# A change to a kernel

A Trainium2 kernel in raw Bass. Each change is traced through the code before it is run; then its result is given, and at the end why.

## The inputs

From the reference program:

~~~python
kernel_name = 'mk_adj_ffn_d1_adj_r2_f91e2a'
~~~

The reference program's inputs, by name, type and shape:

~~~text
x: float32 [64, 128, 384]
adj: float32 [64, 128, 128]
L0_gnn_Wq: float32 [384, 384]
L0_gnn_Wk: float32 [384, 384]
L0_gnn_Wv: float32 [384, 384]
L0_gnn_bv: float32 [384]
L0_gnn_Wo: float32 [384, 384]
L0_gnn_bo: float32 [384]
L0_ffn_router_w: float32 [4, 384]
L0_ffn_router_b: float32 [4]
L0_ffn_w1: float32 [4, 384, 768]
L0_ffn_b1: float32 [4, 768]
L0_ffn_w2: float32 [4, 768, 384]
L0_ffn_b2: float32 [4, 384]
L0_ffn_ln_g: float32 [384]
L0_ffn_ln_b: float32 [384]
~~~

## The kernel

This version passes the check below. Parts that the changes do not touch are left out, as marked.

~~~python
import math
from contextlib import ExitStack
import concourse.bass as bass
from concourse import mybir
F32 = mybir.dt.float32
F32R = mybir.dt.float32r
I32 = mybir.dt.int32
ALU = mybir.AluOpType
ACT = mybir.ActivationFunctionType
AX = mybir.AxisListType
P = 128
BANK = 512
EPS = 1e-5
LOWEST = -3.4028234e38
HIGHEST = 3.4028234e38
# ... lines 16 to 18 left out
def reached(engine, semaphore, count):
    if not isinstance(count, int) or count > 0:
        engine.wait_ge(semaphore, count)
def gnn_moe_kernel(nc, x, adj, Wq, Wk, Wv, bv, Wo, bo, router_w, router_b, w1, b1, w2, b2, ln_g, ln_b, out):
    B, N, D = x.shape
    E, _, F = w1.shape
    HEAD = 32
    HEADS = D // HEAD
    DC = D // P
    FC = F // P
    QUAD = P // HEAD
    PAIRS = B // 2
    K = 2
    SCALE = float(D) ** -0.5
    PTC = HEADS * N // BANK
    HPB = BANK // N
    HALF = F // 2
    FOLDS = 3
    ROUTED = B // 2
    PIECES = E * FC
    FIRST = 5
    FOLDED = N >> FOLDS
    assert FC == 2 * DC and HALF == D and N == P and D % P == 0 and F % P == 0 and HALF <= BANK and B % 4 == 0 and QUAD * DC == HEADS
# ... lines 42 to 48 stand in the diff
        def ps(name, shape, dt=F32):
            return ctx.enter_context(nc.psum_tensor(name, shape, dt))
        def sem(name):
            return ctx.enter_context(nc.semaphore(name))
        ident = sb("ident", [P, P])
# ... lines 54 to 65 left out
        w1_lo = sb("w1_lo", [P, E, DC, F], F32R)
# ... lines 67 to 94 stand in the diff
            if g == 1:
                fold = sb("fold", [P, HEADS, N // 2], F32, s1)
            prob.append(sb(f"prob{g}", [P, HEADS, N], F32, s1))
        pt = [sb(f"pt{c}", [P, BANK], F32, s1) for c in range(PTC)]
# ... lines 99 to 115 stand in the diff
        e_less = sb("e_less", [P, E], F32, s1)
        logit = sb("logit", [P, ROUTED, E], F32, s1)
        hit = sb("hit", [P, ROUTED, E], F32, s1)
# ... lines 119 to 133 left out
        b1_wide = sb("b1_wide", [P, E, 2, HALF])
        ut_in = [sb(f"ut_in{m}", [P, 2, DC, N], F32R) for m in range(2)]
# ... lines 136 to 144 left out
        xz.append(sb("xz2", [P, 2, D]))
        lng_wide = sb("lng_wide", [P, D])
        lnb_wide = sb("lnb_wide", [P, D])
# ... lines 148 to 162 stand in the diff
        wt_mm, wt_hi_done, wt_lo_done = sem("wt_mm"), sem("wt_hi_done"), sem("wt_lo_done")
# ... lines 164 to 166 left out
        xu_stored = [[sem(f"xu_stored{p}{g}") for g in range(2)] for p in range(2)]
        ut_stored = [sem(f"ut_stored{g}") for g in range(2)]
# ... lines 169 to 175 stand in the diff
        pad_done, guard_done, inv12_done, inv_done = sem("pad_done"), sem("guard_done"), sem("inv12_done"), sem("inv_done")
        pt_mm, pt_act, pt_vec = sem("pt_mm"), sem("pt_act"), sem("pt_vec")
        in_mm, inv_taken = sem("in_mm"), sem("inv_taken")
        o_mm, ot_done, ot_hi_done, ot_lo_done = sem("o_mm"), sem("ot_done"), sem("ot_hi_done"), sem("ot_lo_done")
# ... lines 180 to 186 stand in the diff
        piece_hi, piece_lo = sem("piece_hi"), sem("piece_lo")
        hi_stored = [sem(f"hi_stored{p}") for p in range(3)]
        lo_stored = [sem(f"lo_stored{p}") for p in range(3)]
        b1_loaded, b2_loaded, ln_loaded = sem("b1_loaded"), sem("b2_loaded"), sem("ln_loaded")
        xz_loaded = [sem(f"xz_loaded{m}") for m in range(4)]
        ut_loaded = [sem(f"ut_loaded{m}") for m in range(2)]
# ... lines 193 to 200 left out
        gate_copied, y_mm = sem("gate_copied"), sem("y_mm")
# ... lines 202 to 218 stand in the diff
            engine.wait_ge(routed, 2)
# ... lines 220 to 235 left out
        def graph(b, ahead):
            return not isinstance(b, int) or 0 <= b + ahead < B
        def flat(v):
            return v.rearrange("p c n -> p (c n)")
# ... lines 240 to 247 left out
        def _(sp):
            def load_x(t):
                sp.dma_start(x_in[t % 2][:], x[2 * t:2 * t + 2].rearrange("g n d -> n g d")).then_inc(x_loaded[t % 2], 16)
            def load_residual(t):
                sp.dma_start(xu[t % 2][:, :, 0, :], x[2 * t:2 * t + 2].rearrange("g n d -> n g d")).then_inc(xu_loaded[t % 2], 16)
# ... lines 253 to 277 left out
            def store_piece(j):
# ... lines 279 to 282 left out
                else:
                    e, c = (j - PIECES) // FC, (j - PIECES) % FC
# ... lines 285 to 308 stand in the diff
                n = h - 3
# ... lines 310 to 321 stand in the diff
            for g in range(2):
                for p in range(2):
                    sp.wait_ge(xu_stored[p][g], 16 * (B // 4))
                sp.wait_ge(ut_stored[g], 16 * (B // 2))
# ... lines 326 to 363 left out
        def _(pe):
            def split_product(acc, lhs, rhs, start=True, stop=True):
                terms = [(a, b, c) for c in range(len(lhs)) for a, b in ((0, 0), (0, 1), (1, 0))]
                for n, (a, b, c) in enumerate(terms):
                    last = nc.tensor.matmul(acc, lhs[c][a], rhs[c][b], start=start and n == 0,
                                            stop=stop and n == len(terms) - 1)
                return last
            def transpose_weights(m):
                pe.wait_ge(w_loaded[m], 16)
                for dc in range(DC):
                    n = m * DC + dc
                    if n >= 4:
                        pe.wait_ge(wt_lo_done, n - 3)
                    for oc in range(DC):
                        last = nc.tensor.transpose(bank[n % 4][:, oc * P:(oc + 1) * P],
# ... lines 379 to 423 stand in the diff
            def transpose_probs(n, c):
                reached(pe, exp_done, HEADS * n + HPB * (c + 1))
                reached(pe, max_done, QUAD * min(n + 2, B))
# ... lines 427 to 430 left out
                for i in range(HPB):
                    last = nc.tensor.transpose(bank[c][:, i * N:(i + 1) * N], prob[n % 2][:, c * HPB + i, :], ident[:])
# ... lines 433 to 439 stand in the diff
                last.then_inc(in_mm, 1)
            def attend(n):
                p, g = slot(n), n % 2
# ... lines 443 to 449 stand in the diff
                        hh, head = r * DC + c, QUAD * c + r
                        last = nc.tensor.matmul(bank[4][HEAD * r:HEAD * (r + 1), c * N:(c + 1) * N], v_sb[p][g][:, head * HEAD:(head + 1) * HEAD],
                                                pt[hh // HPB][:, (hh % HPB) * N:(hh % HPB + 1) * N], start=True, stop=True)
                last.then_inc(o_mm, 1)
            def transpose_u(n):
# ... lines 455 to 467 stand in the diff
            def logits(half):
# ... lines 469 to 474 left out
                last.then_inc(logit_mm, 1)
            def choice(b, k):
                i = b * K + k
                cell = expert[0:1].rearrange("p b k -> p (b k)")
                cell = cell[:, i:i + 1] if isinstance(i, int) else cell[:, bass.ds(i, 1)]
# ... lines 480 to 486 stand in the diff
                        pe.wait_ge((v_done, x1_done)[s], B)
                    if isinstance(i, int) and i == 3 and s == 0:
# ... lines 489 to 492 left out
                last.then_inc(h_mm, 1)
            pe.wait_ge(ident_ready, 2)
            transpose_weights(0)
            for h in STEPS:
                if h == 0:
# ... lines 498 to 505 stand in the diff
                    pe.wait_ge(piece_lo, PIECES)
# ... lines 507 to 514 left out
                    transpose_probs(h - 1, 1)
# ... lines 516 to 540 stand in the diff
                if last_job(b, k):
# ... lines 542 to 567 left out
            def expert_step(b, m, lap):
                for k in range(K):
# ... lines 570 to 577 left out
                    if graph(b, 0) and not ahead:
                        first_layer(b, k, m, lap, first_e)
                    if isinstance(b, int) and (b, k) == (1, 0):
# ... lines 581 to 587 stand in the diff
        def _(act):
            def round_weights(m):
                for n in range(m * DC, (m + 1) * DC):
                    act.wait_ge(wt_mm, n + 1)
                    nc.scalar.activation(wt_hi[m][:, n % DC, :], bank[n % 4][:, 0:D], ACT.Copy).then_inc(wt_hi_done, 1)
            def round_o(n):
                g = n % 2
                reached(act, ot_done, n + 1)
                reached(act, wo_mm, n - 1)
# ... lines 597 to 605 stand in the diff
                    reached(act, max_done, QUAD * n + r + 1)
# ... lines 607 to 609 left out
                    for c in range(DC):
                        hh, head = r * DC + c, QUAD * c + r
                        nc.scalar.activation(prob[g][:, hh, :], att[g][:, head, :], ACT.Exp, bias=neg_max[g][:, head:head + 1], scale=-1.0,
                                             accum_out=row_sum[g][:, head:head + 1]).then_inc(exp_done, 1)
            def normalise_x1(n):
                p, g = slot(n), n % 2
# ... lines 616 to 636 stand in the diff
                nc.scalar.activation(flat(inv_t[:]), bank[5][:, 0:D], ACT.Copy).then_inc(inv_taken, 1)
            def normalise_x(n):
                g = n % 2
                reached(act, rs1_ready, n + 1)
                reached(act, xt_mm, n - 1)
                nc.scalar.activation(xn[g][:], x_in[slot(n)][:, g, :], ACT.Identity, bias=shift1[g][:], scale=rs1[g][:]).then_inc(xn_done, 1)
            def round_piece(j):
# ... lines 644 to 649 left out
                nc.scalar.activation(rounded, raw_piece.bitcast(F32), ACT.Copy).then_inc(piece_hi, 1)
            def load_w1_hi(e):
                act.dma_start(w1_hi[:, e].bitcast(F32), w1h_dram[e]).then_inc(w1h_loaded, 16)
            def load_w2(first, last):
# ... lines 654 to 702 stand in the diff
            def choice(b, k):
# ... lines 704 to 707 left out
            def activate(b, k, e):
# ... lines 709 to 715 left out
                with act.Else():
# ... lines 717 to 724 left out
                    with act.Else():
# ... lines 726 to 728 left out
                        act.sem_inc(tanh_done, 2)
# ... lines 730 to 746 stand in the diff
                if h == B - 4:
                    tanh_of_gap(0)
                if has(h):
                    exps(h, (0, 1))
# ... lines 751 to 784 stand in the diff
                if h == B - 1:
# ... lines 786 to 805 left out
            def expert_step(b, m, lap):
                for k in range(K):
# ... lines 808 to 815 left out
                    if k == 1 and graph(b, 0):
# ... lines 817 to 822 stand in the diff
            nc.gpsimd.memset(ident[:], 0.0).then_inc(ident_ready, 1)
# ... lines 824 to 842 left out
            def root1(n):
                g = n % 2
                reached(pool, mv1_ready, n + 1)
                reached(pool, xn_done, n - 1)
                nc.gpsimd.tensor_scalar(rs1[g][:], mv1[g][:, 1:2], EPS, None, ALU.add).then_inc(rs1_eps, 1)
                pool.wait_ge(rs1_eps, n + 1)
                nc.gpsimd.tensor_tensor(rs1[g][:], rs1[g][:], neg_half[:], ALU.pow).then_inc(rs1_root, 1)
                pool.wait_ge(rs1_root, n + 1)
                nc.gpsimd.tensor_scalar(shift1[g][:], mv1[g][:, 0:1], rs1[g][:], -1.0, ALU.mult, ALU.mult).then_inc(rs1_ready, 1)
# ... lines 852 to 879 left out
            def add_output_bias(n):
                p, g = slot(n), n % 2
                reached(pool, xu_loaded[p], 16 * (pair(n) // 2 + 1))
                nc.gpsimd.tensor_tensor(xu[p][:, g, 0, :], xu[p][:, g, 0, :], bo_wide[:], ALU.add).then_inc(xbo_done, 1)
            for h in STEPS:
                if 0 <= h - 2 < B - 2:
# ... lines 886 to 901 stand in the diff
# ... lines 902 to 915 left out
        def _(dve):
# ... lines 917 to 921 left out
            def add_bias_and_max(n, quadrants):
                p, g = slot(n), n % 2
                for r in quadrants:
# ... lines 925 to 930 left out
                    for c in range(DC):
                        head = QUAD * c + r
                        last = nc.vector.tensor_tensor_reduce(out=att[g][:, head, :], in0=bank[r][:, c * N:(c + 1) * N], in1=adj_in[p][:, g, :],
                                                              scale=-1.0, scalar=HIGHEST, op0=ALU.add, op1=ALU.min,
# ... lines 935 to 944 stand in the diff
# ... lines 945 to 963 left out
            def take_probs(n):
# ... lines 965 to 974 stand in the diff
                reached(dve, rs1_ready, n - 1)
                nc.vector.bn_stats(st1[g][:], x_in[p][:, g, :]).then_inc(st1_done, 1)
# ... lines 977 to 982 stand in the diff
                reached(dve, o_mm, n + 1)
                reached(dve, inv_taken, n + 1)
                reached(dve, ot_lo_done, n - 1)
                nc.vector.tensor_tensor(flat(ot[g][:]), bank[4][:, 0:D], flat(inv_t[:]), ALU.mult).then_inc(ot_done, 1)
# ... lines 987 to 992 left out
            def take_v(n):
                if n == 0:
                    dve.wait_ge(bv_loaded, 16)
                reached(dve, v_mm, n + 1)
                nc.vector.tensor_tensor(v_sb[slot(n)][n % 2][:], bank[7][:, 0:D], bv_wide[:], ALU.add).then_inc(v_done, 1)
            def rest_of_piece(j):
# ... lines 999 to 1004 stand in the diff
# ... lines 1005 to 1064 left out
            def route_first_half(step):
# ... lines 1066 to 1076 left out
                    route_factors()
# ... lines 1078 to 1094 stand in the diff
                    dve.wait_ge(routed, 1)
                    dve.wait_ge(o_mm, B)
                    dve.wait_ge(b1_loaded, 16)
# ... lines 1098 to 1101 left out
                if has(h - 2):
# ... lines 1103 to 1113 stand in the diff
                if piece(h) is not None:
                    rest_of_piece(piece(h))
# ... lines 1116 to 1123 stand in the diff
                    route_logits(0)
# ... lines 1125 to 1138 left out
            def add_output_bias(b, k, m, lap, e):
                i = b * K + k
                col = (m * K + k) % 4
                z = xz[m][:, 1, :]
                reached(dve, xz_loaded[m], 16 * (lap + 1))
                reached(dve, gate_copied, i + 1)
                reached(dve, bias_done, i)
                nc.vector.scalar_tensor_tensor(out=z, in0=b2_wide[:].rearrange("p e d -> p (e d)")[:, bass.ds(e * D, D)],
                                               scalar=gate_col[:, col, 0:1], in1=z, op0=ALU.mult, op1=ALU.add).then_inc(bias_done, 1)
# ... lines 1148 to 1209 left out
            def expert_step(b, m, lap):
                for k in range(K):
# ... lines 1212 to 1234 left out
                    if k == 1 and graph(b, 0):
# ... lines 1236 to 1241 stand in the diff
def kernel(**inputs):
# ... lines 1243 to 1247 left out
    for name in _INS:
        a = np.ascontiguousarray(inputs[name])
        arrays[f"in_{name}"] = a
        args.append(nc.dram_tensor(f"in_{name}", a.shape, mybir.dt.from_np(a.dtype), kind="ExternalInput").ap())
# ... lines 1252 to 1255 left out
~~~

## The check

Each version is built for the chip and then run in the instruction-level simulator with its race detector on. The run must end, and the outputs must be finite and agree with the reference within bounds. A version can fail by a data race, a semaphore race, a deadlock, NaN or inf, wrong values, a read of memory that it has not written, or a refusal by the build. The simulator fills memory that was never written with NaN and refuses most reads of bytes that still belong to an earlier tile.

## Change 1, to the kernel above

~~~diff
--- before.py
+++ after.py
@@ -42,7 +42,7 @@
     xu_dram = nc.dram_tensor("xu_scratch", (B, N, 2, D), F32, kind="Internal").ap()
     w1h_dram = nc.dram_tensor("w1h_scratch", (E, P, DC, F), F32, kind="Internal").ap()
     w2_dram = nc.dram_tensor("w2_scratch", (P, 2, E, FC, D), F32, kind="Internal").ap()
-    ut_dram = nc.dram_tensor("ut_scratch", (B, P, 2, DC, N), F32, kind="Internal").ap()
+    ut_dram = nc.dram_tensor("ut_scratch", (B, P, DC, N), F32, kind="Internal").ap()
     with ExitStack() as ctx:
         def sb(name, shape, dt=F32, to=ctx):
             return to.enter_context(nc.sbuf_tensor(name, shape, dt))
@@ -67,28 +67,26 @@
         s1 = ExitStack()
         stage_hi = [sb(f"stage_hi{p}", [P, HALF], F32R, s1) for p in range(3)]
         stage_lo = [sb(f"stage_lo{p}", [P, D], F32R, s1) for p in range(3)]
+        raw = ExitStack()
+        w_raw = [sb(f"w_raw{m}", [P, DC, D], F32, raw) for m in range(4)]
+        raw.close()
+        sb("free", [P, 5376], F32, s1)
+        x_in = [sb(f"x_in{p}", [P, 2, D], F32, s1) for p in range(2)]
+        xt_hi = [sb(f"xt_hi{g}", [P, DC, N], F32R, s1) for g in range(2)]
+        xt_lo = [sb(f"xt_lo{g}", [P, DC, N], F32R, s1) for g in range(2)]
+        qk_nat = sb("qk_nat", [P, 2, D], F32, s1)
+        q_t = sb("q_t", [P, DC, N], F32, s1)
+        k_t = sb("k_t", [P, DC, N], F32, s1)
+        xn = [sb(f"xn{g}", [P, D], F32, s1) for g in range(2)]
+        v_sb = [[sb(f"v_sb{p}{g}", [P, D], F32, s1) for g in range(2)] for p in range(2)]
+        bv_wide = sb("bv_wide", [P, D], F32, s1)
+        bo_wide = sb("bo_wide", [P, D], F32, s1)
+        unused = sb("unused", [P, 256], F32, s1)
         wt_hi, wt_lo = [], []
         for m in range(3):
             wt_hi.append(sb(f"wt_hi{m}", [P, DC, D], F32R, s1))
             wt_lo.append(sb(f"wt_lo{m}", [P, DC, D], F32R, s1))
-        x_in = [sb(f"x_in{p}", [P, 2, D], F32, s1) for p in range(2)]
-        xt_hi = [sb("xt_hi0", [P, DC, 2 * N], F32R, s1)]
-        xt_lo = [sb("xt_lo0", [P, DC, 2 * N], F32R, s1)]
-        xn = [sb(f"xn{g}", [P, D], F32, s1) for g in range(2)]
-        v_sb = [[sb(f"v_sb{p}{g}", [P, D], F32, s1) for g in range(2)] for p in range(2)]
-        bv_wide = sb("bv_wide", [P, D], F32, s1)
-        bo_wide = sb("bo_wide", [P, D], F32, s1)
-        unused = sb("unused", [P, 1408], F32, s1)
-        q_t = [sb("q_t0", [P, DC, 2 * N], F32, s1)]
-        k_t = [sb("k_t0", [P, DC, 2 * N], F32, s1)]
-        xt_hi.append(sb("xt_hi1", [P, DC, 2 * N], F32R, s1))
-        xt_lo.append(sb("xt_lo1", [P, DC, 2 * N], F32R, s1))
         adj_in = [sb(f"adj_in{p}", [P, 2, N], F32, s1) for p in range(2)]
-        q_t.append(sb("q_t1", [P, DC, 2 * N], F32, s1))
-        k_t.append(sb("k_t1", [P, DC, 2 * N], F32, s1))
-        raw = ExitStack()
-        w_raw = [sb(f"w_raw{m}", [P, DC, D], F32, raw) for m in range(4)]
-        raw.close()
         att, prob = [], []
         for g in range(2):
             att.append(sb(f"att{g}", [P, HEADS, N], F32, s1))
@@ -99,17 +97,19 @@
         inv_t = sb("inv_t", [P, DC, N], F32, s1)
         inv_sum = [sb(f"inv_sum{g}", [P, HEADS, HEAD], F32, s1) for g in range(2)]
         ot, ot_hi, ot_lo = [], [], []
-        for g in range(2):
+        def attended(g):
             ot.append(sb(f"ot{g}", [P, DC, N], F32, s1))
             ot_hi.append(sb(f"ot_hi{g}", [P, DC, N], F32R, s1))
             ot_lo.append(sb(f"ot_lo{g}", [P, DC, N], F32R, s1))
+        attended(0)
         wt_hi.append(sb("wt_hi3", [P, DC, D], F32R, s1))
         wt_lo.append(sb("wt_lo3", [P, DC, D], F32R, s1))
         xu = [sb(f"xu{p}", [P, 2, 2, D], F32, s1) for p in range(2)]
-        ut_out = [sb(f"ut_out{g}", [P, 2, DC, N], F32R, s1) for g in range(2)]
+        ut_out = [sb(f"ut_out{g}", [P, DC, N], F32, s1) for g in range(2)]
+        attended(1)
         ones = sb("ones", [P, P], F32, s1)
         weighed = sb("weighed", [P, DC, E, ROUTED], F32, s1)
-        sb("free", [P, DC * E * P - P - DC * E * ROUTED], F32, s1)
+        sb("gap", [P, 640], F32, s1)
         rw_t = sb("rw_t", [P, DC, E], F32, s1)
         rb_wide = sb("rb_wide", [P, E], F32, s1)
         e_wide = sb("e_wide", [P, E], F32, s1)
@@ -148,15 +148,16 @@
         xz.append(sb("xz3", [P, 2, D]))
         under = {}
         edge = 0
-        for name, tiles in (("unused", (unused,)), ("qk0", (q_t[0], k_t[0])), ("xt1", (xt_hi[1], xt_lo[1])), ("adj", adj_in), ("qk1", (q_t[1], k_t[1])), ("att0", (att[0],)),
-                            ("prob0", (prob[0],)), ("att1", (att[1],)), ("fold", (fold,)), ("prob1", (prob[1],)),
-                            ("pt", pt), ("inv_t", (inv_t,)), ("inv_sum", inv_sum), ("ot0", (ot[0], ot_hi[0], ot_lo[0])),
-                            ("ot1", (ot[1], ot_hi[1], ot_lo[1]))):
+        for name, tiles in (("unused", (unused,)), ("wq", (wt_hi[0], wt_lo[0])), ("wk", (wt_hi[1], wt_lo[1])), ("wv", (wt_hi[2], wt_lo[2])), ("adj", adj_in),
+                            ("att0", (att[0],)), ("prob0", (prob[0],)), ("att1", (att[1],)), ("fold", (fold,)), ("prob1", (prob[1],)),
+                            ("pt", pt), ("inv_t", (inv_t,)), ("inv_sum", inv_sum), ("ot0", (ot[0], ot_hi[0], ot_lo[0]))):
             width = sum(math.prod(tile[:].shape[1:]) for tile in tiles)
             under[name] = (edge, edge + width)
             edge += width
         assert edge == 2 * E * FC * D
-        bank = [ps(f"bank{i}", [P, BANK]) for i in range(8)]
+        bank = [ps(f"bank{i}", [P, BANK]) for i in range(4)]
+        both = ps("both", [P, 2, BANK])
+        bank += [both[:, 0, :], both[:, 1, :]] + [ps(f"bank{i}", [P, BANK]) for i in range(6, 8)]
         const_ready, small_loaded, ident_ready = sem("const_ready"), sem("small_loaded"), sem("ident_ready")
         bv_loaded = sem("bv_loaded")
         w_loaded = [sem(f"w_loaded{m}") for m in range(4)]
@@ -169,7 +170,7 @@
         st1_done, mv1_ready = sem("st1_done"), sem("mv1_ready")
         rs1_eps, rs1_root, rs1_ready, xn_done = sem("rs1_eps"), sem("rs1_root"), sem("rs1_ready"), sem("xn_done")
         xt_mm, xt_hi_done, xt_lo_done = sem("xt_mm"), sem("xt_hi_done"), sem("xt_lo_done")
-        qk_mm, qk_done = sem("qk_mm"), sem("qk_done")
+        qk_mm, qk_taken, qkt_mm, qk_done = sem("qk_mm"), sem("qk_taken"), sem("qkt_mm"), sem("qk_done")
         v_mm, v_done = sem("v_mm"), sem("v_done")
         s_mm, max_done, exp_done = sem("s_mm"), sem("max_done"), sem("exp_done")
         fold_done, extreme_done, folded_done = sem("fold_done"), sem("extreme_done"), sem("folded_done")
@@ -180,7 +181,8 @@
         wo_mm, xbo_done, x1_done = sem("wo_mm"), sem("xbo_done"), sem("x1_done")
         st2_done, mv2_ready = sem("st2_done"), sem("mv2_ready")
         rs2_eps, rs2_root, rs2_ready, u_done = sem("rs2_eps"), sem("rs2_root"), sem("rs2_ready"), sem("u_done")
-        ut_mm, ut_hi_done, ut_lo_done, pooled_done = sem("ut_mm"), sem("ut_hi_done"), sem("ut_lo_done"), sem("pooled_done")
+        ut_mm, ut_taken, pooled_done = sem("ut_mm"), sem("ut_taken"), sem("pooled_done")
+        ut_rounded, ut_split = sem("ut_rounded"), sem("ut_split")
         weighed_done, logit_mm, logits_taken, route_step, gap_done, tanh_gap, routed = sem("weighed_done"), sem("logit_mm"), sem("logits_taken"), sem("route_step"), sem("gap_done"), sem("tanh_gap"), sem("routed")
         w1_loaded, w1h_loaded, w2_loaded = [sem(f"w1_loaded{e}") for e in range(E)], sem("w1h_loaded"), sem("w2_loaded")
         piece_loaded = [sem(f"piece_loaded{p}") for p in range(3)]
@@ -202,17 +204,13 @@
         bias_done, z_added, z_centred = sem("bias_done"), sem("z_added"), sem("z_centred")
         x_based, out_ready = sem("x_based"), sem("out_ready")
         block = ctx.enter_context(nc.Block())
-        STEPS = range(-6, B + 4)
+        STEPS = range(-4, B + 4)
         def has(n):
             return 0 <= n < B
-        def has_qk(h):
-            return -2 <= h < B - 2
         def pair(n):
             return n // 2
         def slot(n):
             return (n // 2) % 2
-        def qk_count(h):
-            return 2 * (min(h, B - 3) + 3)
         def expert_steps(engine, step):
             for b in range(4):
                 step(b, b % 4, b // 4)
@@ -285,24 +283,28 @@
                     sp.dma_start(w2_dram[:, 1, e, c], stage_hi[j % 3][:].bitcast(F32)).then_inc(hi_stored[j % 3], 16)
                     sp.dma_start(w2_dram[:, 0, e, c], stage_lo[j % 3][:].bitcast(F32)).then_inc(lo_stored[j % 3], 16)
             def load_ut(b, m):
-                source = ut_dram[b] if isinstance(b, int) else ut_dram[bass.ds(b, 1)].rearrange("o p s c n -> (o p) s c n")
-                sp.dma_start(ut_in[m % 2][:].bitcast(F32), source).then_inc(ut_loaded[m % 2], 16)
+                source = ut_dram[b] if isinstance(b, int) else ut_dram[bass.ds(b, 1)].rearrange("o p c n -> (o p) c n")
+                sp.dma_start(ut_in[m % 2][:, 1].bitcast(F32), source).then_inc(ut_loaded[m % 2], 16)
             for h in STEPS:
                 t = h // 2
-                if h % 2 == 1 and 2 <= t + 4 < PAIRS:
-                    reached(sp, xn_done, 2 * (t + 2) + 2)
-                    load_x(t + 4)
+                if h % 2 == 1 and 2 <= t + 3 < PAIRS:
+                    reached(sp, xn_done, 2 * (t + 1) + 2)
+                    load_x(t + 3)
+                if h % 2 == 1 and 2 <= t < PAIRS:
+                    for g in range(2):
+                        sp.wait_ge(xu_stored[t % 2][g], 16 * (t // 2))
+                    load_residual(t)
                 if piece(h - 1) is not None:
                     store_piece(piece(h - 1))
                 if piece(h + 1) is not None and piece(h + 1) >= PIECES:
                     load_piece(piece(h + 1))
                 if 1 <= h <= E:
                     load_w1(h - 1)
-                if h == B - 1:
+                if h == B - 3:
                     sp.wait_ge(xt_mm, B)
                     sp.wait_ge(ut_stored[0], 16)
                     load_ut(0, 0)
-                if h == B:
+                if h == B - 1:
                     sp.wait_ge(o_mm, B - 2)
                     sp.wait_ge(ut_stored[1], 16)
                     load_ut(1, 1)
@@ -310,12 +312,8 @@
                 if has(n):
                     reached(sp, u_done, n + 1)
                     sp.dma_start(xu_dram[n], xu[slot(n)][:, n % 2]).then_inc(xu_stored[slot(n)][n % 2], 16)
-                    reached(sp, ut_lo_done, n + 1)
-                    sp.dma_start(ut_dram[n], ut_out[n % 2][:].bitcast(F32)).then_inc(ut_stored[n % 2], 16)
-                if h % 2 == 0 and 2 <= t < PAIRS:
-                    for g in range(2):
-                        sp.wait_ge(xu_stored[t % 2][g], 16 * (t // 2))
-                    load_residual(t)
+                    reached(sp, ut_taken, n + 1)
+                    sp.dma_start(ut_dram[n], ut_out[n % 2][:]).then_inc(ut_stored[n % 2], 16)
                 if h % 2 == 1 and 2 <= t + 2 < PAIRS:
                     reached(sp, max_done, QUAD * (2 * t + 2))
                     load_adj(t + 2)
@@ -379,45 +377,46 @@
                                                    w_raw[m][:, oc, dc * P:(dc + 1) * P], ident[:])
                     last.then_inc(wt_mm, 1)
             def scores(n):
-                p, cols = slot(n), slice((n % 2) * N, (n % 2 + 1) * N)
-                reached(pe, qk_done, qk_count(2 * pair(n) - 1))
+                reached(pe, qk_done, 2 * (n + 1))
                 reached(pe, max_done, QUAD * n)
                 reached(pe, pt_act, 2 * (n - 1))
                 reached(pe, pt_vec, n - 1)
                 reached(pe, pooled_done, n - 3)
+                reached(pe, ut_taken, n - 3)
                 for c in range(DC):
                     for r in range(QUAD):
                         rows = slice(HEAD * r, HEAD * (r + 1))
-                        last = nc.tensor.matmul(bank[r][:, c * N:(c + 1) * N], q_t[p][rows, c, cols], k_t[p][rows, c, cols],
+                        last = nc.tensor.matmul(bank[r][:, c * N:(c + 1) * N], q_t[rows, c, :], k_t[rows, c, :],
                                                 start=True, stop=True)
                 last.then_inc(s_mm, 1)
-            def project_qk(h):
-                m, t = h % 2, pair(h + 2)
-                if h < 0:
-                    pe.wait_ge(wt_lo_done, (m + 1) * DC)
-                reached(pe, xt_lo_done, 2 * t + 2)
-                reached(pe, qk_done, qk_count(h - 1))
-                reached(pe, ot_done, h - 1)
-                reached(pe, inv_taken, h - 1)
-                for oc in range(DC):
-                    acc = bank[4 + oc // 2][:, (oc % 2) * 2 * N:(oc % 2 + 1) * 2 * N]
-                    last = split_product(acc, [(wt_hi[m][:, c, oc * P:(oc + 1) * P], wt_lo[m][:, c, oc * P:(oc + 1) * P]) for c in range(DC)],
-                                         [(xt_hi[t % 2][:, c, :], xt_lo[t % 2][:, c, :]) for c in range(DC)])
-                    if oc > 0:
-                        last.then_inc(qk_mm, 1)
+            def project_qk(n):
+                if n == 0:
+                    pe.wait_ge(wt_lo_done, 2 * DC)
+                reached(pe, xt_lo_done, n + 1)
+                reached(pe, ot_done, n - 2)
+                reached(pe, inv_taken, n - 2)
+                for m in range(2):
+                    last = split_product(both[:, m, 0:D], [(xt_hi[n % 2][:, c, :], xt_lo[n % 2][:, c, :]) for c in range(DC)],
+                                         [(wt_hi[m][:, c, :], wt_lo[m][:, c, :]) for c in range(DC)])
+                last.then_inc(qk_mm, 1)
+            def transpose_qk(n):
+                reached(pe, qk_taken, n + 1)
+                for m in range(2):
+                    for c in range(DC):
+                        last = nc.tensor.transpose(both[:, m, c * N:(c + 1) * N], qk_nat[:, m, c * P:(c + 1) * P], ident[:])
+                    last.then_inc(qkt_mm, 1)
             def project_v(n):
-                p, cols = slot(n), slice((n % 2) * N, (n % 2 + 1) * N)
                 if n == 0:
                     pe.wait_ge(wt_lo_done, 3 * DC)
-                if n == B - 8:
+                if n == B - 9:
                     pe.wait_ge(logits_taken, 1)
                 reached(pe, xt_lo_done, n + 1)
                 reached(pe, v_done, n)
-                split_product(bank[7][:, 0:D], [(xt_hi[p][:, c, cols], xt_lo[p][:, c, cols]) for c in range(DC)],
+                split_product(bank[7][:, 0:D], [(xt_hi[n % 2][:, c, :], xt_lo[n % 2][:, c, :]) for c in range(DC)],
                               [(wt_hi[2][:, c, :], wt_lo[2][:, c, :]) for c in range(DC)]).then_inc(v_mm, 1)
             def project_o(n):
                 reached(pe, ot_lo_done, n + 1)
-                reached(pe, xt_lo_done, min(n + 7, B))
+                reached(pe, xt_lo_done, min(n + 5, B))
                 g = n % 2
                 split_product(bank[6][:, 0:D], [(ot_hi[g][:, c, :], ot_lo[g][:, c, :]) for c in range(DC)],
                               [(wt_hi[3][:, c, :], wt_lo[3][:, c, :]) for c in range(DC)]).then_inc(wo_mm, 1)
@@ -433,7 +432,7 @@
                 last.then_inc(pt_mm, 1)
             def spread_inverse(n):
                 reached(pe, inv_done, n + 1)
-                reached(pe, qk_done, qk_count(n + 1))
+                reached(pe, qk_done, 2 * min(n + 3, B))
                 reached(pe, inv_taken, n)
                 for c in range(DC):
                     last = nc.tensor.transpose(bank[5][:, c * N:(c + 1) * N], inv_sum[n % 2][:, QUAD * c:QUAD * (c + 1)].rearrange("p h d -> p (h d)"), ident[:])
@@ -443,7 +442,7 @@
                 reached(pe, pt_act, 2 * n + 2)
                 reached(pe, pt_vec, n + 1)
                 reached(pe, v_done, n + 1)
-                reached(pe, qk_done, qk_count(n + 1))
+                reached(pe, qk_done, 2 * min(n + 3, B))
                 reached(pe, ot_done, n)
                 for c in range(DC):
                     for r in range(QUAD):
@@ -455,13 +454,14 @@
                 reached(pe, u_done, n + 1)
                 reached(pe, max_done, QUAD * min(n + 4, B))
                 reached(pe, pooled_done, n)
+                reached(pe, ut_taken, n)
                 for c in range(DC):
                     last = nc.tensor.transpose(bank[3][:, c * N:(c + 1) * N], xu[slot(n)][:, n % 2, 1, c * P:(c + 1) * P], ident[:])
                 last.then_inc(ut_mm, 1)
             def transpose_x(n):
                 reached(pe, xn_done, n + 1)
                 reached(pe, xt_lo_done, n)
-                reached(pe, x1_done, n - 6)
+                reached(pe, x1_done, n - 4)
                 for c in range(DC):
                     last = nc.tensor.transpose(bank[6][:, c * N:(c + 1) * N], xn[n % 2][:, c * P:(c + 1) * P], ident[:])
                 last.then_inc(xt_mm, 1)
@@ -480,7 +480,7 @@
                 return pe.value_load(cell, min_val=0, max_val=E - 1)
             def first_layer(b, k, m, lap, e):
                 i = b * K + k
-                reached(pe, ut_loaded[m % 2], 16 * (2 * lap + m // 2 + 1))
+                reached(pe, ut_split, b + 1)
                 for s in range(2):
                     reached(pe, hid_done, 2 * i + s - 3)
                     if isinstance(i, int) and i == 1:
@@ -498,8 +498,10 @@
                     pe.wait_ge(wt_lo_done, 4 * DC)
                 if has(h):
                     scores(h)
-                if has_qk(h):
-                    project_qk(h)
+                if has(h + 1):
+                    project_qk(h + 1)
+                if h == -1:
+                    transpose_weights(3)
                 if h == B + 1:
                     pe.wait_ge(routed, 1)
                     pe.wait_ge(w1h_loaded, 16 * E)
@@ -516,25 +518,24 @@
                 if h == B:
                     transpose_probs(B - 1, 2)
                     project_o(B - 2)
+                if has(h + 1):
+                    transpose_qk(h + 1)
                 if has(h - 3):
                     transpose_u(h - 3)
                 if has(h - 1) and h != B:
                     transpose_probs(h - 1, 2)
+                if has(h + 1):
+                    project_v(h + 1)
                 if has(h - 1):
                     spread_inverse(h - 1)
-                if has(h + 2):
-                    project_v(h + 2)
                 if h == B - 11:
                     logits(0)
                 if has(h - 1):
                     attend(h - 1)
-                if has(h + 5):
-                    transpose_x(h + 5)
-                if h == -4:
-                    transpose_weights(1)
-                    transpose_weights(2)
-                if h == -2:
-                    transpose_weights(3)
+                if has(h + 3):
+                    transpose_x(h + 3)
+                if h in (-3, -2):
+                    transpose_weights(h + 4)
             def transpose_act(b, k):
                 i = b * K + k
                 _, _, banks = act_tiles(b, k)
@@ -581,7 +582,7 @@
                         logits(1)
                     if graph(b, -1):
                         if isinstance(b, int) and b == 1 and k == 0:
-                            pe.wait_ge(w2_loaded, 16 * 8)
+                            pe.wait_ge(w2_loaded, 16 * 5)
                         second_layer(b - 1, k, m - 1, second_e)
             expert_steps(pe, expert_step)
         @block.scalar
@@ -597,9 +598,9 @@
                 reached(act, ot_lo_done, n - 1)
                 nc.scalar.activation(flat(ot_hi[g][:]), flat(ot[g][:]), ACT.Copy).then_inc(ot_hi_done, 1)
             def round_x(n):
-                p, cols = slot(n), slice((n % 2) * N, (n % 2 + 1) * N)
                 reached(act, xt_mm, n + 1)
-                nc.scalar.activation(xt_hi[p][:, :, cols], bank[6][:, 0:D].rearrange("p (c n) -> p c n", c=DC), ACT.Copy).then_inc(xt_hi_done, 1)
+                reached(act, v_mm, n - 1)
+                nc.scalar.activation(xt_hi[n % 2][:], bank[6][:, 0:D].rearrange("p (c n) -> p c n", c=DC), ACT.Copy).then_inc(xt_hi_done, 1)
             def exps(n, quadrants):
                 g = n % 2
                 for r in quadrants:
@@ -616,21 +617,19 @@
                 reached(act, rs2_ready, n + 1)
                 reached(act, ut_mm, n - 3)
                 nc.scalar.activation(xu[p][:, g, 1, :], xu[p][:, g, 0, :], ACT.Identity, bias=shift2[g][:], scale=rs2[g][:]).then_inc(u_done, 1)
-            def take_qk(h):
-                m, p = h % 2, slot(h + 2)
-                to, scale = (q_t[p], SCALE) if m == 0 else (k_t[p], 1.0)
-                reached(act, qk_mm, 2 * (h + 2) + 1)
-                nc.scalar.activation(to[:, 0:2, :], bank[4][:].rearrange("p (c n) -> p c n", c=2), ACT.Copy, scale=scale).then_inc(qk_done, 1)
-                reached(act, qk_mm, 2 * (h + 2) + 2)
-                nc.scalar.activation(to[:, 2, :], bank[5][:, 0:2 * N], ACT.Copy, scale=scale).then_inc(qk_done, 1)
+            def take_qk(n):
+                reached(act, s_mm, n)
+                for m, (to, scale) in enumerate(((q_t, SCALE), (k_t, 1.0))):
+                    reached(act, qkt_mm, 2 * n + m + 1)
+                    nc.scalar.activation(flat(to[:]), both[:, m, 0:D], ACT.Copy, scale=scale).then_inc(qk_done, 1)
             def take_probs(n, c):
                 reached(act, pt_mm, PTC * n + c + 1)
                 nc.scalar.activation(pt[c][:], bank[c][:], ACT.Copy).then_inc(pt_act, 1)
-            def round_u(n):
+            def take_u(n):
                 g = n % 2
                 reached(act, ut_mm, n + 1)
                 reached(act, ut_stored[g], 16 * (n // 2))
-                nc.scalar.activation(flat(ut_out[g][:, 0]), bank[3][:, 0:D], ACT.Copy).then_inc(ut_hi_done, 1)
+                nc.scalar.activation(flat(ut_out[g][:]), bank[3][:, 0:D], ACT.Copy).then_inc(ut_taken, 1)
             def take_inverse(n):
                 reached(act, in_mm, n + 1)
                 reached(act, ot_done, n)
@@ -654,49 +653,44 @@
                 cols = slice(under[first][0], under[last][1])
                 act.dma_start(w2_both[:].rearrange("p h e c d -> p (h e c d)")[:, cols].bitcast(F32),
                               w2_dram.rearrange("p h e c d -> p (h e c d)")[:, cols]).then_inc(w2_loaded, 16)
-            def load_under_projections(h):
-                if h == FIRST + 2 * PIECES + 3:
+            def load_under_stages(h):
+                e = h - (FIRST + 2 * PIECES + 3)
+                if e == 0:
                     for p in range(3):
                         act.wait_ge(hi_stored[p], 16 * (2 * PIECES // 3))
                         act.wait_ge(lo_stored[p], 16 * (PIECES // 3))
-                    load_w1_hi(0)
-                if h == B - 4:
+                if 0 <= e < E - 1:
+                    load_w1_hi(e)
+                if h == B - 3:
                     act.wait_ge(xn_done, B)
-                    act.wait_ge(v_mm, B - 2)
-                    act.wait_ge(qk_mm, 2 * B - 2)
-                    act.dma_start(b1_wide[:].rearrange("p e s f -> p (e s f)"), b1.rearrange("(o e) f -> o (e f)", o=1).partition_broadcast(P)).then_inc(b1_loaded, 16)
-                    load_w1_hi(1)
-                if h == B - 3:
-                    act.wait_ge(qk_mm, 2 * B)
-                    load_w1_hi(2)
-                    act.wait_ge(s_mm, B - 2)
-                    load_w2("unused", "qk0")
-            def load_under_values():
+                    load_w1_hi(E - 1)
+            def load_under_projections():
                 act.wait_ge(v_mm, B)
-                load_w1_hi(3)
-                load_w2("xt1", "xt1")
+                load_w2("unused", "wv")
             def load_under_scores():
                 act.wait_ge(s_mm, B)
-                act.wait_ge(exp_done, HEADS * (B - 1))
-                act.wait_ge(fold_done, FOLDS * (B - 1))
-                act.wait_ge(pt_mm, PTC * (B - 1))
-                load_w2("qk1", "prob0")
+                act.wait_ge(qkt_mm, 2 * B)
+                act.dma_start(b1_wide[:].rearrange("p e s f -> p (e s f)"), b1.rearrange("(o e) f -> o (e f)", o=1).partition_broadcast(P)).then_inc(b1_loaded, 16)
+            def load_under_probs(n):
+                act.wait_ge(pt_mm, PTC * (n + 1))
+                if n == B - 2:
+                    act.wait_ge(max_done, QUAD * B)
+                    act.wait_ge(exp_done, HEADS * (B - 1))
+                    act.wait_ge(fold_done, FOLDS * (B - 1))
+                    load_w2("adj", "prob0")
+                else:
+                    load_w2("prob1", "prob1")
             def load_under_exps():
                 act.wait_ge(exp_done, HEADS * B)
                 act.wait_ge(fold_done, FOLDS * B)
                 load_w2("att1", "fold")
-                act.wait_ge(max_done, QUAD * B)
-                load_w2("adj", "adj")
-            def load_under_probs():
-                act.wait_ge(pt_mm, PTC * B)
-                load_w2("prob1", "prob1")
             def load_under_attended():
                 act.wait_ge(ot_done, B)
                 act.wait_ge(wo_mm, B - 1)
                 load_w2("pt", "ot0")
-            def load_under_output():
-                act.wait_ge(wo_mm, B)
-                load_w2("ot1", "ot1")
+            def round_ut(b, m, lap):
+                reached(act, ut_loaded[m % 2], 16 * (2 * lap + m // 2 + 1))
+                nc.scalar.activation(flat(ut_in[m % 2][:, 0]), flat(ut_in[m % 2][:, 1]).bitcast(F32), ACT.Copy).then_inc(ut_rounded, 1)
             def tanh_of_gap(half):
                 act.wait_ge(gap_done, half + 1)
                 nc.scalar.activation(g_tmp[:, 1, :], g_tmp[:, 0, :], ACT.Tanh, scale=0.5).then_inc(tanh_gap, 1)
@@ -730,17 +724,17 @@
                         act.sem_inc(square_done, 1)
                         act.sem_inc(seed_half, 1)
             for h in STEPS:
-                if h == B - 2:
-                    load_under_values()
+                if h == B - 1:
+                    load_under_projections()
                 if h == B + 1:
                     load_under_attended()
                 if 0 <= h - 2 < B - 2:
                     round_o(h - 2)
                 if h == B:
                     nc.scalar.preload_act_table(ACT.Gelu)
-                if has(h + 4):
-                    round_x(h + 4)
-                if h == -3:
+                if has(h + 2):
+                    round_x(h + 2)
+                if h == -2:
                     round_weights(1)
                 if piece(h) is not None:
                     round_piece(piece(h))
@@ -751,34 +745,38 @@
                 if h == B - 1:
                     exps(h, (2, 3))
                 if h == B + 2:
-                    load_under_output()
                     act.wait_ge(routed, 1)
+                    act.wait_ge(wo_mm, B)
                     for g in range(2):
                         act.wait_ge(xu_stored[0][g], 16 * (B // 4))
                     activate(0, 0, choice(0, 0))
                 if has(h - 3):
                     normalise_x1(h - 3)
-                if has_qk(h):
-                    take_qk(h)
-                    load_under_projections(h)
+                load_under_stages(h)
                 if has(h - 1):
                     take_probs(h - 1, 0)
                     take_probs(h - 1, 1)
+                if has(h + 1):
+                    take_qk(h + 1)
                 if h == B - 1:
                     load_under_scores()
-                if h == B:
-                    load_under_probs()
+                if h in (B - 1, B):
+                    load_under_probs(h - 1)
+                if h == B - 1:
+                    round_ut(0, 0, 0)
+                if h == B + 1:
+                    round_ut(1, 1, 0)
                 if has(h - 3):
-                    round_u(h - 3)
+                    take_u(h - 3)
                 if has(h - 1):
                     take_inverse(h - 1)
-                if has(h + 5):
-                    normalise_x(h + 5)
-                if h == -5:
+                if has(h + 3):
+                    normalise_x(h + 3)
+                if h == -3:
                     round_weights(0)
-                if h == -3:
+                if h == -2:
                     round_weights(2)
-                if h == -2:
+                if h == -1:
                     round_weights(3)
                 if has(h) and h != B - 1:
                     exps(h, (2, 3))
@@ -817,6 +815,8 @@
                         split_act_hi(b, 0, m)
                     if graph(b, 0):
                         invert(b, k, e)
+                    if k == 0 and graph(b, 1) and not (isinstance(b, int) and b < 1):
+                        round_ut(b + 1, (m + 1) % 4, lap + (m + 1) // 4)
             expert_steps(act, expert_step)
         @block.gpsimd
         def _(pool):
@@ -886,16 +886,16 @@
                     rest_of_o(h - 2)
                 if has(h - 1):
                     guard_sums(h - 1)
+                if h == 2:
+                    pool.wait_ge(small_loaded, 16 * (2 + DC))
+                if has(h - 2):
+                    add_output_bias(h - 2)
                 if has(h - 3):
                     root2(h - 3)
                 if has(h):
                     fold_scores(h)
-                if h == 0:
-                    pool.wait_ge(small_loaded, 16 * (2 + DC))
-                if has(h - 1):
-                    add_output_bias(h - 1)
-                if has(h + 6):
-                    root1(h + 6)
+                if has(h + 4):
+                    root1(h + 4)
             pool.wait_ge(routed, 1)
             def expert_step(b, m, lap):
                 if graph(b, -2):
@@ -935,10 +935,12 @@
                                                               accum_out=neg_max[g][:, head:head + 1])
                     last.then_inc(max_done, 1)
             def rest_of_x(n):
-                p, cols = slot(n), slice((n % 2) * N, (n % 2 + 1) * N)
                 reached(dve, xt_hi_done, n + 1)
-                nc.vector.tensor_tensor(xt_lo[p][:, :, cols], bank[6][:, 0:D].rearrange("p (c n) -> p c n", c=DC),
-                                        xt_hi[p][:, :, cols].bitcast(F32), ALU.subtract).then_inc(xt_lo_done, 1)
+                nc.vector.tensor_tensor(flat(xt_lo[n % 2][:]), bank[6][:, 0:D], flat(xt_hi[n % 2][:]).bitcast(F32), ALU.subtract).then_inc(xt_lo_done, 1)
+            def take_qk(n):
+                reached(dve, qk_mm, n + 1)
+                reached(dve, qkt_mm, 2 * n)
+                nc.vector.tensor_copy(qk_nat[:], both[:, :, 0:D]).then_inc(qk_taken, 1)
             def greatest_part(n):
                 reached(dve, fold_done, FOLDS * (n + 1))
                 reached(dve, extreme_done, n + 1)
@@ -965,10 +967,6 @@
                 c = PTC - 1
                 reached(dve, pt_mm, PTC * n + c + 1)
                 nc.vector.tensor_copy(pt[c][:], bank[c][:]).then_inc(pt_vec, 1)
-            def rest_of_u(n):
-                g = n % 2
-                reached(dve, ut_hi_done, n + 1)
-                nc.vector.tensor_tensor(flat(ut_out[g][:, 1]), bank[3][:, 0:D], flat(ut_out[g][:, 0]).bitcast(F32), ALU.subtract).then_inc(ut_lo_done, 1)
             def input_stats(n):
                 p, g = slot(n), n % 2
                 reached(dve, x_loaded[p], 16 * (pair(n) // 2 + 1))
@@ -977,6 +975,7 @@
                 dve.wait_ge(st1_done, n + 1)
                 nc.vector.bn_aggr(mv1[g][:], st1[g][:]).then_inc(mv1_ready, 1)
             def sum_nodes(n):
+                reached(dve, ut_mm, n + 1)
                 nc.vector.tensor_reduce(pooled[:, n, :], bank[3][:, 0:D].rearrange("p (c n) -> p c n", c=DC), AX.X, ALU.add).then_inc(pooled_done, 1)
             def divide(n):
                 g = n % 2
@@ -999,6 +998,10 @@
                 raw_piece, rounded = piece_tiles(j)
                 dve.wait_ge(piece_hi, j + 1)
                 nc.vector.tensor_tensor(raw_piece, raw_piece.bitcast(F32), rounded.bitcast(F32), ALU.subtract).then_inc(piece_lo, 1)
+            def rest_of_ut(b, m, lap):
+                reached(dve, ut_rounded, b + 1)
+                raw_half = flat(ut_in[m % 2][:, 1])
+                nc.vector.tensor_tensor(raw_half, raw_half.bitcast(F32), flat(ut_in[m % 2][:, 0]).bitcast(F32), ALU.subtract).then_inc(ut_split, 1)
             steps = [0]
             def chained(instruction):
                 steps[0] += 1
@@ -1078,17 +1081,19 @@
                 if step == 6:
                     route_gates(0)
             for h in STEPS:
-                if h == -4:
+                if h == -3:
                     rest_of_weights(0)
                 if has(h):
                     add_bias_and_max(h, (0, 1))
-                if has(h + 4):
-                    rest_of_x(h + 4)
-                if h == -3:
+                if has(h + 2):
+                    rest_of_x(h + 2)
+                if h == -2:
                     rest_of_weights(1)
                     rest_of_weights(2)
                 if has(h):
                     add_bias_and_max(h, (2, 3))
+                if has(h + 1):
+                    take_qk(h + 1)
                 if has(h - 1):
                     invert_sums(h - 1)
                 if h == B + 1:
@@ -1103,11 +1108,11 @@
                     residual(h - 2)
                 if has(h - 1):
                     take_probs(h - 1)
-                if has(h - 3):
-                    rest_of_u(h - 3)
-                if has(h + 6):
-                    input_stats(h + 6)
-                if h == -2:
+                if h in (B, B + 1):
+                    rest_of_ut(h - B, h - B, 0)
+                if has(h + 4):
+                    input_stats(h + 4)
+                if h == -1:
                     rest_of_weights(3)
                 if has(h - 3):
                     sum_nodes(h - 3)
@@ -1116,8 +1121,8 @@
                 route_first_half(h - (B - 10))
                 if has(h - 1):
                     divide(h - 1)
-                if has(h + 2):
-                    take_v(h + 2)
+                if has(h + 1):
+                    take_v(h + 1)
                 if h == B - 12:
                     weigh(0)
                 if h == B - 11:
@@ -1236,6 +1241,8 @@
                         split_act_lo(b, 0, m)
                     if graph(b, 0):
                         activate_second(b, k, e)
+                    if k == 0 and graph(b, 1) and not (isinstance(b, int) and b < 1):
+                        rest_of_ut(b + 1, (m + 1) % 4, lap + (m + 1) // 4)
             expert_steps(dve, expert_step)
 _INS = ["x", "adj", "L0_gnn_Wq", "L0_gnn_Wk", "L0_gnn_Wv", "L0_gnn_bv", "L0_gnn_Wo", "L0_gnn_bo", "L0_ffn_router_w",
         "L0_ffn_router_b", "L0_ffn_w1", "L0_ffn_b1", "L0_ffn_w2", "L0_ffn_b2", "L0_ffn_ln_g", "L0_ffn_ln_b"]
~~~

### Trace

1. The hunks, in order.
- `ut_dram` loses its hi/lo axis.
- The SBUF layout is redrawn: `w_raw` under `free`, single `q_t`/`k_t`, new `qk_nat`, per-graph `xt_hi`/`xt_lo`, `ot1` moved behind `ut_out`, `gap` 640.
- The `under` table changes, and banks 4 and 5 become `both`.
- Semaphores `qk_taken`, `qkt_mm`, `ut_taken`, `ut_rounded`, `ut_split` are added; `ut_hi_done` and `ut_lo_done` go.
- STEPS starts at -4.
- SP: x, residual and ut loads shift.
- PE: q/k are projected per graph and then transposed; `project_v` and `transpose_x` move.
- ACT: `take_qk`, `take_u`, `load_under_*`, `round_ut`.
- Pool: `add_output_bias` and `root1` shift.
- DVE: `take_qk`, `rest_of_ut`, `sum_nodes`; `rest_of_u` is removed.

2. Sizes. The old `take_qk` shows DC=3, so D=384, HEADS=12, F=768 and PTC=3. The new `under` table sums to 256+3·2304+512+1536+1536+1536+768+1536+1536+384+768+1152 = 18432. With E=4 that equals 2·4·6·384, so the assert holds. Words ahead of `unused`: old 2304+6912+1536+1536+768+1536+768 = 15360; new 2304+5376+7680 = 15360. `w_raw` takes 4608 of the 5376 in `free`. Behind the w2 area, `ut_out` plus `ot1` is 1920 against 1536, and `gap` is 384 smaller than 1024 for B=64. The later addresses stay.

3. Overlays. `w1_hi` and its successors are partly allocated in left-out lines; the waits imply `w1_hi` at 0, `b1_wide` at 9216 and `ut_in` at 12288. `w1_hi[3]` then covers the tail of `free` plus `x_in`, and its load follows `xn_done, B`. `b1_wide` covers xt, `qk_nat`, `q_t` and `k_t`: ACT has waited `v_mm, B`, then `s_mm, B` and `qkt_mm, 2 * B`. `ut_in[0]` covers `xn` and waits `xt_mm, B`. `ut_in[1]` covers `v_sb[0]`, whose last user is graph B-3; `o_mm, B - 2` includes it. The w2 loads are unused–wv, adj–prob0, prob1, att1–fold and pt–ot0: five, matching `16 * 5`.

4. Start-up. At h=-3 `normalise_x(0)` has `root1(0)` from h=-4. PE then runs `transpose_x(0)` and `transpose_weights(1)`, whose n=4 and 5 need `wt_lo_done` 1 and 2 from DVE's h=-3. At h=-2 weights 2 need 3, 4 and 5. At h=-1 `project_qk(0)` needs 6 and weights 3 need up to 8, produced on DVE at h=-2 without anything PE issues later. x pair 2 loads at h=-1 after `xn_done` 2, before `input_stats(4)` at h=0. No cycle appears here.

5. Does `project_qk` overwrite `both` before ACT has read the earlier transposes? At h=0 `scores(0)` stands ahead of `project_qk(1)` and waits `qk_done, 2`; at a middle h it waits 2(h+1). `ot_done, n - 2` and `inv_taken, n - 2` cover banks 4 and 5 after attend and inverse. `transpose_qk` waits `qk_taken`. `spread_inverse(h-1)` and `attend(h-1)` wait `2 * min(n + 3, B)`, which includes graph h+1. ACT reads m=0 in bank 4 while PE writes m=1 in bank 5, which are different banks. DVE's copy spans two banks; the Trainium skill's advanced-details page allows one instruction to read several PSUM banks.

6. Buffers of that path. `qk_nat` is rewritten after `qkt_mm, 2 * n`. `q_t` and `k_t` are rewritten after `s_mm, n`, so scores(n-1) has read them. `xt_hi[n % 2]` is rewritten after `v_mm, n - 1`, which covers graph n-2; its qk products stand earlier on PE, where matmuls complete in order. `xt_lo` follows `xt_hi_done`.

7. Residual. `load_residual(t)` runs at h=2t+1; graph 2t-3 was stored at h=2t, and the waits are `16 * (t // 2)`. `add_output_bias(2t)` runs at h=2t+2. `residual(h-2)` gives `x1_done` h-1, which is what `transpose_x(h+3)` asks for with n-4.

8. The split of u in the expert phase. The DMA fills half 1; ACT writes half 0 after `ut_loaded`; DVE subtracts after `ut_rounded`; PE waits `ut_split, b + 1`. Graph 0 is split at h=B, before the printed expert phase, and graph 1 at h=B+1. For b≥1 the next graph is split in step b. The SP side of later loads is left out, so its exact place cannot be traced.

9. Bank 3. The removed `rest_of_u` carried `reached(dve, ut_hi_done, n + 1)`. DVE's two reads, the subtraction and then `sum_nodes`, therefore followed ACT's read. Now ACT's `take_u` has `reached(act, ut_mm, n + 1)` and reads `bank[3][:, 0:D]`; DVE's `sum_nodes` has `reached(dve, ut_mm, n + 1)` and reads the same columns. Does another line put one after the other?

10. Take graph 0 at h=3. Both reads open when `transpose_u(0)` raises `ut_mm` to 1. ACT comes from `take_qk(4)`, which needs PE's earlier transposes. DVE comes from `take_probs(2)`, which needs `transpose_probs(2, 2)` just after `transpose_u(0)`, and from `input_stats(7)`. DVE never waits on `ut_taken`, and ACT never waits on `pooled_done` ahead of `take_u(0)`. PE collects both counters only before the next write. Graph 30 at h=33 and graph 63 at h=66 have the same two lines, so the two readers remain unordered.

11. Is a read beside a read harmless? The Trainium skill's PSUM page says two engines on one bank and quadrant at once raise a collision, ScalarE read with VectorE read included, and that readers mostly get wrong data. Bytes are not overwritten, so an ordinary write race is absent; the conflict is over the bank.

12. Weighing. Layout, deadlock and the q/k rework close on printed lines. The remaining fault is the unordered pair of readers of bank 3, repeated for each graph from h=3 on. Actual overlap depends on timing, and a checker might ignore pairs of reads, so a pass stays possible. The likeliest first report is a PSUM bank conflict between `take_u` and `sum_nodes`.

Verdict before the run: it fails with a data race (chance of passing: 44 in 100).

### Result

The version failed with a data race.

~~~text
PsumBankConflict: PSUM bank conflict (core 0): DVE READ(bank3) and the earlier Activation READ(bank3) both use PSUM bank 3, partitions 0-31, and nothing orders them: the earlier instruction is Activation instruction #88 and engine DVE is only synchronized with Activation instructions through #83.
Prior Instruction I-24152 : ACT Activation wait:S[ut_mm]>=1 out=[dt.float32@ut_out0_set:[[384, 128], [1, 384]]] in=[dt.float32@bank3_set:[[512, 128], [1, 384]], 0, 1, 0] func=ActivationFunctionType.Copy  update:S[ut_taken]++1
Current Instruction I-35489 : DVE TensorReduce wait:S[ut_mm]>=1 out=[dt.float32@pooled_set:[[192, 128], [1, 3]]] in=[dt.float32@bank3_set:[[512, 128], [128, 3], [1, 128]]] op=AluOpType.add axis=AxisListType.X  update:S[pooled_done]++1
Prior Instruction Traceback:
  File
~~~

## Trying a fix

Steps 9 to 11 found this. Activation #88 is `take_u(0)` reading bank3 into `ut_out0`; DVE's TensorReduce is `sum_nodes(0)`, synchronized only through Activation #83. Both wait for `ut_mm` at 1. The repair makes `sum_nodes(n)` wait for `ut_taken` at n + 1, restoring the order removed with `rest_of_u`.

~~~diff
--- before.py
+++ after.py
@@ -976,5 +976,5 @@
                 nc.vector.bn_aggr(mv1[g][:], st1[g][:]).then_inc(mv1_ready, 1)
             def sum_nodes(n):
-                reached(dve, ut_mm, n + 1)
+                reached(dve, ut_taken, n + 1)
                 nc.vector.tensor_reduce(pooled[:, n, :], bank[3][:, 0:D].rearrange("p (c n) -> p c n", c=DC), AX.X, ALU.add).then_inc(pooled_done, 1)
             def divide(n):
~~~

`ut_taken` at n + 1 means ACT has finished reading bank 3 for graph n, and ACT itself waited for `ut_mm`, so the PE write stays ordered too. The wait could close a cycle, but both engines reach graph n at h=n+3 and the kernel before the change had the same direction. The moved `project_v` beside the left-out waits of `logits`, and the untraced expert-phase loads, remain the main risks. Chance of passing: 74 in 100.

The patched version passed the check.

The run confirms that one changed wait in `sum_nodes` is enough and that no cycle arises; the patched version was not run on a chip. The patch cures the fault: `take_u` finishes reading the bank before DVE starts. It gives up only the overlap of the two reads, which was the fault, and keeps the whole redesign. The reverse order, `take_u` waiting for `pooled_done` at n + 1, would also order these two readers, untested here.

## Why change 1 failed

The Trainium skill's PSUM page decides it: two engines may not use one bank and quadrant at once, reads against reads included. Before change 1, `rest_of_u` held DVE with `reached(dve, ut_hi_done, n + 1)`, and so `sum_nodes` behind it. By that page, overlapping reads on a chip raise the collision error, the run completes with status 1004, and readers mostly get wrong data. The failing version on a chip: not run.

The trace in hindsight. The forecast before the first run was right, and steps 9 and 10 decided it. The recounts hold: 18432 words in the `under` table, 15360 ahead of `unused`, 1920 against 1536 offset by `gap` 640 in place of 1024. The `pooled` pitch of 192 fits B=64 and DC=3.

Step 12's doubt that a checker "might ignore pairs of reads" is settled: it reports them. Step 3 rested on left-out allocations of `w1_hi`, and step 8 left the later SP loads open; the patched version's pass shows no fault from either in the simulator. In step 10, "DVE never waits on `ut_taken`" covered left-out DVE lines too; for this pair the message confirms the lack of order. The risk that the try's forecast saw in the moved `project_v` beside `logits` did not come true.

To carry over. When a change removes an instruction, check whether its wait was also the only order for later instructions of its engine against another engine's accesses to the same PSUM bank and quadrant, reads included; a shared wait on the producing matmul or transpose does not keep two readers of one bank and quadrant apart.
